# A change to a kernel

A Trainium2 kernel in raw Bass for eight cores. Each change is traced through the code before it is run; then its result is given, and at the end why.

## The inputs

From the reference program:

~~~python
kernel_name = 'mk_seq_preln_d1_jaxref_1024_e7882f'
def setup_inputs(seed: int = 0):
    np.random.seed(seed)
    _w = jnp.asarray
    def _L0_attn_setup():
        import jax, jax.numpy as jnp
        import numpy as np
        import math
        EMBED_DIM = 1024
        NUM_HEADS = 16
        NUM_KV_HEADS = 16
        DEPTH = 12
        HEAD_DIM = EMBED_DIM // NUM_HEADS // 2
        LAMBDA_INIT = 0.8 - 0.6 * math.exp(-0.3 * DEPTH)
        EPS = 1e-05
        THETA = 0.0001
        def rope(q):
            b, s, h, d = q.shape
            pos = jnp.arange(s, dtype=jnp.float32)[:, None]
            freq = 1.0 / THETA ** (2.0 * jnp.arange(d // 2, dtype=jnp.float32) / d)
            ang = pos * freq
            cos = jnp.cos(ang)[None, :, None, :].astype(q.dtype)
            sin = jnp.sin(ang)[None, :, None, :].astype(q.dtype)
            qr = q.reshape(b, s, h, d // 2, 2)
            q0, q1 = (qr[..., 0], qr[..., 1])
            out = jnp.stack([q0 * cos - q1 * sin, q0 * sin + q1 * cos], axis=-1)
            return out.reshape(q.shape)
        key = jax.random.key(seed)
        ks = jax.random.split(key, 10)
        d = EMBED_DIM
        sd = 1.0 / math.sqrt(d)
        return {'x': jax.random.normal(ks[0], (1, 2048, d), dtype=jnp.float32), 'Wq': jax.random.normal(ks[1], (d, d), dtype=jnp.float32) * sd, 'Wk': jax.random.normal(ks[2], (d, d), dtype=jnp.float32) * sd, 'Wv': jax.random.normal(ks[3], (d, d), dtype=jnp.float32) * sd, 'Wo': jax.random.normal(ks[4], (d, d), dtype=jnp.float32) * sd, 'lambda_q1': jax.random.normal(ks[5], (HEAD_DIM,), dtype=jnp.float32) * 0.1, 'lambda_k1': jax.random.normal(ks[6], (HEAD_DIM,), dtype=jnp.float32) * 0.1, 'lambda_q2': jax.random.normal(ks[7], (HEAD_DIM,), dtype=jnp.float32) * 0.1, 'lambda_k2': jax.random.normal(ks[8], (HEAD_DIM,), dtype=jnp.float32) * 0.1, 'subln_g': jnp.ones((2 * HEAD_DIM,), dtype=jnp.float32)}
    _L0_attn_in = _L0_attn_setup()
    def _L0_ffn_setup():
        import jax, jax.numpy as jnp
        import numpy as np
        B, S, D, E = (4, 4096, 1024, 8)
        key = jax.random.key(seed)
        ks = jax.random.split(key, 6)
        scale = 1.0 / np.sqrt(D)
        return {'tokens': jax.random.normal(ks[0], (B, S, D), dtype=jnp.float32), 'gate_w': jax.random.normal(ks[1], (D, E), dtype=jnp.float32) * scale, 'w0': jax.random.normal(ks[2], (D, D), dtype=jnp.float32) * scale, 'b0': jax.random.normal(ks[3], (D,), dtype=jnp.float32) * 0.01, 'w1': jax.random.normal(ks[4], (D, D), dtype=jnp.float32) * scale, 'b1': jax.random.normal(ks[5], (D,), dtype=jnp.float32) * 0.01}
    _L0_ffn_in = _L0_ffn_setup()
    _d = {
        "L0_attn_x": _L0_attn_in["x"],
        "L0_attn_Wq": _L0_attn_in["Wq"],
        "L0_attn_Wk": _L0_attn_in["Wk"],
        "L0_attn_Wv": _L0_attn_in["Wv"],
        "L0_attn_Wo": _L0_attn_in["Wo"],
        "L0_attn_lambda_q1": _L0_attn_in["lambda_q1"],
        "L0_attn_lambda_k1": _L0_attn_in["lambda_k1"],
        "L0_attn_lambda_q2": _L0_attn_in["lambda_q2"],
        "L0_attn_lambda_k2": _L0_attn_in["lambda_k2"],
        "L0_attn_subln_g": _L0_attn_in["subln_g"],
        "L0_ffn_gate_w": _L0_ffn_in["gate_w"],
        "L0_ffn_w0": _L0_ffn_in["w0"],
        "L0_ffn_b0": _L0_ffn_in["b0"],
        "L0_ffn_w1": _L0_ffn_in["w1"],
        "L0_ffn_b1": _L0_ffn_in["b1"],
    }
    _x0 = _d["L0_attn_x"]
    _d["L0_attn_x"] = jax.random.normal(jax.random.fold_in(jax.random.key(seed), 1), (4, 4096, 1024), dtype=_x0.dtype)
    del _x0
    return _d
~~~

## The kernel

This version passes the check below. Parts that the changes do not touch are left out, as marked.

~~~python
import numpy as np
import ml_dtypes
import concourse.bass as bass
import concourse.mybir as mybir
from concourse.bass_utils import run_bass_kernel_spmd
from contextlib import ExitStack
F32 = mybir.dt.float32
BF16 = mybir.dt.bfloat16
AF = mybir.ActivationFunctionType
ALU = mybir.AluOpType
AX = mybir.AxisListType
B, S, D = 4, 4096, 1024
QT = 2048
NT = 32
NCH = 8
LAMBDA_INIT = 0.8 - 0.6 * float(np.exp(-3.6))
EPS = 1e-5
SCALE = float(1.0 / np.sqrt(32.0))
NU = 32
US = 2 * NT
NTL = NU * US
RING = 8
SLOTS = (0, 6, 12, 22, 28, 34, 40, 46, 52, 58)
SS_STEP, NORM_STEP = 18, 20
class Count:
    def __init__(self):
        self.n = 0
    def up(self, by=1):
        self.n += by
        return self.n
def unit(u):
    if u < 16:
        return u // 2, u % 2
    return (u - 16, 2) if u < 24 else (u - 24, 3)
def key_seq(u, m):
    return (u // 2) * 2 + m if u < 16 else 2 * u - 16 + m
def key_end(ks):
    u = 2 * (ks // 2) + 1 if ks < 16 else 16 + (ks - 16) // 2
    return (2 * u + ks % 2 + 1) * NT
def value_seq(u):
    return u // 2 if u < 16 else u - 8
def value_end(vs):
    u = 2 * vs + 1 if vs < 8 else vs + 8
    return (2 * u + 2) * NT
def slot_of(ls):
    for k, at in enumerate(SLOTS):
        if at <= ls < at + 6:
            return k, ls - at
    return None, None
def side_of(u, k):
    if u < 12:
        q, s = u // 4 + 1, (u % 4) * 10 + k
        if s < 16:
            return ("k", q, s // 2, s % 2)
        if s < 24:
            return ("q", q, (s - 16) // 2, s % 2)
        return ("v", q, s - 24)
    for c, u0 in ((0, 16), (1, 20), (2, 25)):
        if u0 <= u < u0 + 4:
            return tail_of(c, (u - u0) * 10 + k)
    return None
def tail_of(c, s):
    if s < 8:
        return ("wo", c, s // 2, s % 2)
    if 9 <= s < 21:
        t, a = (s - 9) // 3, (s - 9) % 3
        return ("g", c, t) if a == 2 else ("t", c, t, a)
    if 21 <= s < 29:
        return ("e", c, 0, (s - 21) // 2, (s - 21) % 2)
    if 31 <= s < 39:
        return ("e", c, 1, (s - 31) // 2, (s - 31) % 2)
    return None
def tail_slot(u, k):
    for c, u0 in ((0, 16), (1, 20), (2, 25)):
        if u0 <= u < u0 + 4:
            return c, (u - u0) * 10 + k
    return None, None
def use_numbers():
    use, rot = {}, {}
    def add(label):
        use[label] = len(use)
        if label[0] in "kq" and label[-1] == 1:
            rot[label[:3]] = len(rot)
    for t in range(NT + 4):
        c, part = t // 4 - 1, t % 4
        if c < 0:
            continue
        if part == 0:
            add(("k", 0, c, 0))
            add(("k", 0, c, 1))
        elif part == 1 and c < 4:
            add(("q", 0, c, 0))
            add(("q", 0, c, 1))
        elif part >= 2:
            add(("v", 0, 2 * c + part - 2))
        if c == 4 and part == 1:
            add(("n", 0, 0))
            add(("n", 0, 2))
    add(("n", 0, 1))
    first = len(use)
    for u in range(NU + 1):
        for ls in range(US):
            k, ph = slot_of(ls)
            if ls == SS_STEP and u >= 1:
                add(("ss", u - 1))
            if ls == NORM_STEP and u < 12 and u % 4:
                add(("n", u // 4 + 1, u % 4 - 1))
            if u < NU and ph == 0 and side_of(u, k):
                add(side_of(u, k))
    last = len(use)
    for s in range(40):
        if tail_of(3, s):
            add(tail_of(3, s))
    return use, rot, first, last
USE, ROT, FIRST_MAIN, FIRST_END = use_numbers()
def stored_all(kind, q, b):
    return 32 * sum(1 for k, r in ROT.items() if k[:2] == (kind, q) and r % 2 == b)
def square_set(q, ev):
    if q == 0:
        return ((0, None), (0, ("n", 0, 0)), (1, None))[ev]
    return ((0, ("n", 0, 1) if q == 1 else ("n", q - 1, 2)),
            (1, ("n", 0, 2) if q == 1 else ("n", q - 1, 1)),
            (0, ("n", q, 0)))[ev]
def build_program():
    nc = bass.Bass("TRN2", target_bir_lowering=False)
    def din(name, shape, dt=F32):
        return nc.dram_tensor(name, shape, dt, kind="ExternalInput").ap()
    def dint(name, shape, dt=BF16):
        return nc.dram_tensor(name, shape, dt, kind="Internal").ap()
    x_d = din("x", [S, D])
    wk_d = din("wk", [D, D])
    wq_d = din("wq", [D, D])
    wv_d = din("wv", [D, D])
# ... lines 134 to 148 left out
    out_d = nc.dram_tensor("out", [QT, D], F32, kind="ExternalOutput").ap()
# ... lines 150 to 155 left out
    def sem(name):
        return st.enter_context(nc.semaphore(name))
    def sb(scope, name, shape, dt):
        return scope.enter_context(nc.sbuf_tensor(name, shape, dt))
    def ps(scope, name, shape, dt):
        return scope.enter_context(nc.psum_tensor(name, shape, dt))
# ... lines 162 to 164 left out
    s_wk = sem("s_wk")
    s_wq = sem("s_wq")
    s_wv = sem("s_wv")
# ... lines 168 to 175 left out
    s_pu = sem("s_pu")
# ... lines 177 to 204 left out
    s_ast = [[sem(f"s_ast{i}_{b}") for b in range(2)] for i in range(4)]
# ... lines 206 to 260 left out
    wk = sb(p1, "wk_s", [128, NCH * 256], BF16)
    wq = sb(p1, "wq_s", [128, NCH * 256], BF16)
    wv = sb(p1, "wv_s", [128, NCH * 256], BF16)
# ... lines 264 to 278 left out
    wo = sb(p2, "wo_s", [128, NCH * D], BF16)
# ... lines 280 to 308 left out
    PRO_BANKS = (psP, psX, psY, psZ, pr[0], pr[1])
    END_BANKS = (psP, pn[0], pn[1], pn[2], pn[3])
    def bank_of(label):
        k = USE[label]
        if k < FIRST_MAIN:
            return PRO_BANKS[k % 6]
        if k < FIRST_END:
            return psP
        return END_BANKS[(k - FIRST_END) % 5]
    def taken_before(label):
        k = USE[label]
        if k < FIRST_MAIN:
            return max(k - 5, 0)
        return k if k < FIRST_END else k - 4
    hT_v = hT.rearrange("p (c t) -> p c t", c=NCH)
    attn_v = attn_s.rearrange("(g p) t -> p g t", p=128)
    def sync_program(sp):
        for dst, src in ((identb, identb_d), (identf, identf_d), (onesblk, onesblk_d),
                         (ones32, ones32_d), (blk8, blk8_d), (gvec, gvec_d)):
            sp.dma_start(out=dst[:, :], in_=src[:, :]).then_inc(s_cst, 16)
        sp.dma_start(out=lamv[:, :], in_=lamv_d[0:1, :].partition_broadcast(128)).then_inc(s_cst, 16)
# ... lines 330 to 339 left out
        def load_keys(u, m):
            ks = key_seq(u, m)
            p = unit(u)[0]
            q, b = p // 2, ks % 3
            if ks == 0:
                sp.wait_ge(s_kz, 2)
            for i in range(2):
                if stored_all("k", q, i) > 0:
                    sp.wait_ge(s_kst[q][i], stored_all("k", q, i))
            if ks >= 3:
                sp.wait_ge(s_smm, key_end(ks - 3))
            for hd in range(2):
                m8 = 4 * (p % 2) + 2 * hd + m
                for e in range(2):
                    r = 64 * hd + 16 * e
                    sp.dma_start(out=Kb[b][r:r + 16, :], in_=K_s[q, e, m8 * 16:m8 * 16 + 16, :]
                                 ).then_inc(s_kld[b], 16)
        def load_values(u):
            vs, p = value_seq(u), unit(u)[0]
            for i in range(2):
                sp.wait_ge(s_vst[p // 2][i], 128)
            if vs >= 2:
                sp.wait_ge(s_satt, value_end(vs - 2))
            sp.dma_start(out=Vb[vs % 2][:, :], in_=V_s[p, :, :]).then_inc(s_vld[vs % 2], 16)
        def load_queries(u):
            p, qc = unit(u)
            q, b = p // 2, u % 3
            for i in range(2):
                if stored_all("q", q, i) > 0:
                    sp.wait_ge(s_qst[q][i], stored_all("q", q, i))
            sp.wait_ge(s_mst, 16 * (q + 1))
            if u >= 3:
                sp.wait_ge(s_smm, US * (u - 2))
            for m in range(2):
                for hd in range(2):
                    m8 = 4 * (p % 2) + 2 * hd + m
                    for e in range(2):
                        r = 64 * hd + 16 * e
                        sp.dma_start(out=Qb[b][m][r:r + 16, :],
                                     in_=Q_s[q, e, m8 * 16:m8 * 16 + 16, qc * 512:qc * 512 + 512]
                                     ).then_inc(s_qld[b], 16)
                    sp.dma_start(out=Qb[b][m][64 * hd + 32:64 * hd + 33, :],
                                 in_=M_s[q, m8:m8 + 1, :]).then_inc(s_qld[b], 16)
        def load_chunk(c):
            for b in range(2):
                if c >= 2 or b == c:
                    sp.wait_ge(s_ast[c][b], 128 if c < 2 else 64)
            if c == 0:
                sp.wait_ge(s_w2, 16)
            else:
                sp.wait_ge(s_pu, USE[("wo", c - 1, 3, 1)] + 1)
            sp.dma_start(out=attT.rearrange("p (g t) -> p g t", g=NCH)[:, :, :],
                         in_=attn_v[:, :, c * 512:(c + 1) * 512]).then_inc(s_atl, 16)
            for t in range(4):
                if c >= 1:
                    sp.wait_ge(s_y, 8 * (c - 1) + 4 + t + 1)
                r = c * 512 + t * 128
                sp.dma_start(out=x1[t][:, :], in_=x_d[r:r + 128, :]).then_inc(s_x1l[t], 16)
        for u in range(NU):
            new = u >= 16 or u % 2 == 0
            if new:
                load_keys(u, 0)
                load_values(u)
            load_queries(u)
            if new:
                load_keys(u, 1)
            if u in (16, 20, 25):
                load_chunk((u - 16) // 4)
        load_chunk(3)
        for t in range(4):
            sp.wait_ge(s_out[t], 64)
    def tensor_program(te):
        te.wait_ge(s_cst, 112)
        def open_use(label):
            if taken_before(label) > 0:
                te.wait_ge(s_pe, taken_before(label))
            return bank_of(label)
        def project(label, lo, hi):
            kind, q = label[0], label[1]
            bank = open_use(label) if lo == 0 else bank_of(label)
            if lo == 0:
                te.wait_ge({"k": s_wk, "q": s_wq, "v": s_wv}[kind], 16 * (q + 1))
            if kind == "v":
                for n in range(2 * lo, 2 * hi):
# ... lines 424 to 438 left out
        def norms(q, ev):
            bank = open_use(("n", q, ev))
            sq = (sqA, sqB)[square_set(q, ev)[0]]
            c0 = 4 if ev == 1 else 0
            te.wait_ge(s_sqv, ROT[("q", q, 3) if ev == 2 else ("k", q, c0 + 3)] + 1)
            for j in range(4):
                mm = te.matmul(bank[32 * j:32 * j + 32, :], blk8[:, :], sq[j][:, :],
                               start=True, stop=True, tile_position=(0, 32 * j),
                               skip_group_check=True)
            mm.then_inc(s_pu, 1)
# ... lines 449 to 508 left out
        def sum_tiles(k):
            n, j = k // NT, k % NT
            if j == 3 and n >= 1:
                te.wait_ge(s_zf, n)
            for q in range(4):
                p0 = (k - 3 + q) % RING * 1024
                for hd in range(2):
                    c0 = 64 * (q % 2) + 32 * hd
                    mm = te.matmul(psZ[c0:c0 + 32, :], ones32[:, :],
                                   pt[:, p0 + hd * 512:p0 + hd * 512 + 512],
                                   start=(j == 3 and q < 2), stop=(j == NT - 1 and q >= 2),
                                   tile_position=(0, c0), skip_group_check=True)
            mm.then_inc(s_zb, 1)
        def sum_squares(u):
            bank = open_use(("ss", u))
            te.wait_ge(s_csq, u + 1)
            te.matmul(bank[:, :], onesblk[:, :], xs[:, :], start=True, stop=True).then_inc(s_pu, 1)
# ... lines 526 to 558 left out
        def expert(label, lo, hi):
# ... lines 560 to 567 left out
            if hi == NCH:
                mm.then_inc(s_pu, 1)
        def side(label, lo, hi):
            kind = label[0]
            if kind in "kqv":
                project(label, lo, hi)
            elif kind == "wo":
                out_proj(label, lo, hi)
            elif kind == "t":
                turn_h2(label, lo, hi)
            elif kind == "g":
                gate(label, lo, hi)
            else:
                expert(label, lo, hi)
        for i in range(NTL + US):
# ... lines 583 to 589 left out
                    sum_tiles(k)
            if u >= 1 and ls == SS_STEP:
                sum_squares(u - 1)
            if u < 12 and u % 4 and ls == NORM_STEP:
                norms(u // 4 + 1, u % 4 - 1)
            slot, ph = slot_of(ls)
            if u < NU and slot is not None and ph < 4 and side_of(u, slot):
                side(side_of(u, slot), 2 * ph, 2 * ph + 2)
        te.wait_ge(s_se, NTL)
        for s in range(40):
            if tail_of(3, s):
                side(tail_of(3, s), 0, NCH)
    def vector_program(ve):
        dv = Count()
        def step(inst):
            inst.then_inc(s_dv, 1)
            ve.wait_ge(s_dv, dv.up())
# ... lines 607 to 626 left out
        def shift(t):
            a, o = t % 4, 2 * (t % 4)
            ve.wait_ge(s_rstd, t + 1)
            ve.tensor_scalar(rst[:, 8 + a:9 + a], mv[:, o:o + 1], rst[:, 4 + a:5 + a], -1.0,
                             op0=ALU.mult, op1=ALU.mult).then_inc(s_nmr, 1)
        def rotate(label):
            kind, q, c, e = label
            bank = bank_of(label)
            r = ROT[label[:3]]
            if q == 0:
                ve.wait_ge(s_tab[c // 2], 32)
            if r >= 1 and e == 0:
                ve.wait_ge(s_rt, r)
            ve.wait_ge(s_pu, USE[label] + 1)
            cs, sn = cosT[:, c * 512:c * 512 + 512], sinT[:, c * 512:c * 512 + 512]
            if e == 0:
                ve.tensor_tensor(tec[:, :], bank[:, :], cs, op=ALU.mult)
                ve.tensor_tensor(tes[:, :], bank[:, :], sn, op=ALU.mult).then_inc(s_pe, 1)
            else:
                ve.tensor_tensor(tos[:, :], bank[:, :], sn, op=ALU.mult)
                ve.tensor_tensor(toc[:, :], bank[:, :], cs, op=ALU.mult).then_inc(s_pe, 1)
# ... lines 648 to 655 left out
        def largest(q, ev):
            label = ("n", q, ev)
            ve.wait_ge(s_pu, USE[label] + 1)
            ve.reduce_max(red[:, :], bank_of(label)[:, :], axis=AX.X).then_inc(s_pe, 1)
            ve.wait_ge(s_pe, USE[label] + 1)
            for j in range(4):
                i = ve.tensor_copy(mx[:, 4 * ev + j:4 * ev + j + 1], red[32 * j:32 * j + 32, :])
            step(i)
        def shift_product():
            ve.reduce_max(mx[:, 12:13], mx[:, 0:8], axis=AX.X)
            step(ve.reduce_max(mx[:, 13:14], mx[:, 8:12], axis=AX.X))
            ve.tensor_tensor(mx[:, 14:15], mx[:, 12:13], mx[:, 13:14], op=ALU.mult).then_inc(s_mp, 1)
        def shift_row(q):
            ve.wait_ge(s_ms, q + 1)
            if q >= 1:
                ve.wait_ge(s_mst, 16 * q)
            ve.tensor_scalar(mrow[:, :], ones8[:, :], mx[0:8, 15:16], -1.0, op0=ALU.mult,
                             op1=ALU.mult).then_inc(s_mr, 1)
# ... lines 674 to 697 left out
        def take_group(n):
            ve.wait_ge(s_satt, (n + 1) * NT)
            step(ve.tensor_copy(xs[:, :], psX[:, :]))
            ve.tensor_tensor(asum[:, :], xs[:, :], psY[:, :], op=ALU.add).then_inc(s_xy, 1)
            ve.wait_ge(s_zb, (n + 1) * NT // 4)
            step(ve.tensor_copy(zc[:, :], psZ[:, :]))
            ve.tensor_tensor(zs[:, :], zc[0:64, :], psZ[64:128, :], op=ALU.add).then_inc(s_zf, 1)
            ve.wait_ge(s_zf, n + 1)
        def invert(part):
            i = ve.reciprocal(zc[0:64, part * 128:part * 128 + 128], zs[:, part * 128:part * 128 + 128])
            if part == 3:
                step(i)
        def spread():
            for part in range(4):
                h0 = 32 * (part // 2)
                i = ve.tensor_copy(zrep[32 * part:32 * part + 32, :], zc[h0:h0 + 32, :])
            step(i)
        def first_map(u):
            ve.wait_ge(s_xy, 2 * u + 1)
            step(ve.tensor_tensor(t1[u % 2][:, :], asum[:, :], zrep[:, :], op=ALU.mult))
# ... lines 718 to 724 left out
        def mean_square(u):
            ve.wait_ge(s_pu, USE[("ss", u)] + 1)
            ve.tensor_scalar(ubuf[:, :], bank_of(("ss", u))[:, :], 1.0 / 64, float(EPS),
                             op0=ALU.mult, op1=ALU.add).then_inc(s_cu, 1)
            ve.wait_ge(s_cu, u + 1)
            ve.nop().then_inc(s_pe, 1)
        def finish_unit(u):
            ve.wait_ge(s_cr, u + 1)
            if u >= 2:
                p, qc = unit(u - 2)
                ve.wait_ge(s_ast[qc][u % 2], 16 * (p + 1 if qc < 2 else p // 2 + 1))
            ve.scalar_tensor_tensor(anbuf[u % 2][:, :], t1[u % 2][:, :], gg[:, 0:1], ubuf[:, :],
                                    op0=ALU.mult, op1=ALU.mult).then_inc(s_can, 1)
        def add_residual(label):
            _, c, t, h = label
            ve.wait_ge(s_pu, USE[label] + 1)
            ve.wait_ge(s_x1l[t], 16 * (c + 1))
            ve.tensor_tensor(x1[t][:, h * 512:h * 512 + 512], bank_of(label)[:, :],
                             x1[t][:, h * 512:h * 512 + 512], op=ALU.add).then_inc(s_pe, 1)
        def keep_turned(label):
            _, c, t, a = label
            ve.wait_ge(s_pu, USE[label] + 1)
            if 4 * c + t >= 2:
                ve.wait_ge(s_h2t, 2 * (4 * c + t - 2) + a + 1)
            ve.tensor_copy(h2f[t % 2][:, a * 512:a * 512 + 512], bank_of(label)[:, :]
                           ).then_inc(s_pe, 1)
        def keep_logits(label):
            _, c, t = label
            ve.wait_ge(s_pu, USE[label] + 1)
            ve.tensor_copy(lg[:, 8 * t:8 * t + 8], bank_of(label)[:, 0:8]).then_inc(s_pe, 1)
        def keep_expert(label):
            _, c, e, t, h = label
            ve.wait_ge(s_pu, USE[label] + 1)
            if e == 0 and c >= 1 and h == 0:
                ve.wait_ge(s_out[t], 16 * c)
            if e == 1:
                ve.wait_ge(s_y, 8 * c + t + 1)
            ve.tensor_tensor(zb[t][:, h * 512:h * 512 + 512], bank_of(label)[:, :],
                             bbc[e][:, h * 512:h * 512 + 512], op=ALU.add).then_inc(s_pe, 1)
        def take(label):
            kind = label[0]
            if kind in "kq":
                rotate(label)
            elif kind == "v":
                keep_values(label)
            elif kind == "wo":
                add_residual(label)
            elif kind == "t":
                keep_turned(label)
            elif kind == "g":
                keep_logits(label)
            else:
                keep_expert(label)
        def stats2(c, t):
            ve.wait_ge(s_pe, USE[("wo", c, t, 1)] + 1)
            ve.bn_stats(bst[:, 0:6], x1[t][:, 0:512])
            step(ve.bn_stats(bst[:, 6:12], x1[t][:, 512:1024]))
            step(ve.bn_aggr(mv[:, 2 * t:2 * t + 2], bst[:, 0:12]))
            if t == 3:
                ve.tensor_scalar(rst[:, 0:4], mv[:, 0:8].rearrange("p (t k) -> p t k", k=2)[:, :, 1],
                                 float(EPS), None, op0=ALU.add).then_inc(s_v2, 1)
        def normalize2(c, t):
            ve.wait_ge(s_r2, c + 1)
            if 4 * c + t >= 2:
                ct = (c, t - 2) if t >= 2 else (c - 1, t + 2)
                ve.wait_ge(s_pu, USE[("t", ct[0], ct[1], 1)] + 1)
            ve.tensor_scalar(h2[t % 2][:, :], x1[t][:, :], mv[:, 2 * t:2 * t + 1], rst[:, 4 + t:5 + t],
                             op0=ALU.subtract, op1=ALU.mult).then_inc(s_h2, 1)
        def first_choice(c):
            lg3 = lg.rearrange("p (t e) -> p t e", e=8)
            ve.wait_ge(s_pe, USE[("g", c, 3)] + 1)
            step(ve.reduce_max(gs[:, 0:4], lg3, axis=AX.X))
            m1 = gs[:, 0:4].unsqueeze(2).to_broadcast([128, 4, 8])
            ve.tensor_tensor(lgd.rearrange("p (t e) -> p t e", e=8)[:, :, :], lg3, m1,
                             op=ALU.subtract).then_inc(s_g1, 1)
            ve.tensor_tensor(gs[:, 4:8], lg3[:, :, 0], gs[:, 0:4], op=ALU.is_equal)
            step(ve.tensor_tensor(lgm.rearrange("p (t e) -> p t e", e=8)[:, :, :], lg3, m1,
                                  op=ALU.is_equal))
            step(ve.scalar_tensor_tensor(lgm[:, :], lgm[:, :], -1e30, lg[:, :], op0=ALU.mult,
                                         op1=ALU.add))
            lgm3 = lgm.rearrange("p (t e) -> p t e", e=8)
            step(ve.reduce_max(gs[:, 8:12], lgm3, axis=AX.X))
            ve.tensor_tensor(gs[:, 12:16], lgm3[:, :, 1], gs[:, 8:12], op=ALU.is_equal)
            ve.tensor_tensor(gs[:, 16:20], gs[:, 8:12], gs[:, 0:4], op=ALU.subtract
                             ).then_inc(s_g2, 1)
        def gate_factors(c):
            ve.wait_ge(s_ge, 2 * c + 2)
            step(ve.reduce_sum(gs[:, 20:24], lgd.rearrange("p (t e) -> p t e", e=8)[:, :, :], axis=AX.X))
            step(ve.reciprocal(gs[:, 24:28], gs[:, 20:24]))
            ve.tensor_tensor(gs[:, 32:36], gs[:, 4:8], gs[:, 24:28], op=ALU.mult)
            step(ve.tensor_tensor(gs[:, 28:32], gs[:, 12:16], gs[:, 40:44], op=ALU.mult))
            step(ve.tensor_tensor(gs[:, 36:40], gs[:, 28:32], gs[:, 24:28], op=ALU.mult))
        def add_expert(c, e, t):
            ve.wait_ge(s_sil, 8 * c + 4 * e + t + 1)
            dst = (x1[t], zb[t])[e]
            ve.scalar_tensor_tensor(dst[:, :], zb[t][:, :], gs[:, 32 + 4 * e + t:33 + 4 * e + t],
                                    x1[t][:, :], op0=ALU.mult, op1=ALU.add).then_inc(s_y, 1)
        def after(c, s):
            if s < 8 and s % 2 == 1:
                stats2(c, s // 2)
            if s >= 8 and s <= 17 and (s - 8) % 3 == 0:
                normalize2(c, (s - 8) // 3)
            if s == 20:
                first_choice(c)
            if s == 22:
                gate_factors(c)
            if s in (29, 39):
                for t in range(4):
                    add_expert(c, (s - 29) // 10, t)
        for i in range(NTL + US):
            u, ls = i // US, i % US
            if ls == 1 and u >= 1:
                take_group(2 * u - 1)
            if ls == 33 and u < NU:
                take_group(2 * u)
            slot, ph = slot_of(ls)
            if u < NU and ph == 3 and side_of(u, slot):
                take(side_of(u, slot))
            if u < NU and ph == 5 and tail_slot(u, slot)[0] is not None:
                after(*tail_slot(u, slot))
            if (ls in (4, 5, 6, 7) and u >= 1) or (ls in (38, 39, 40, 41) and u < NU):
                invert((ls - 4) % 34)
            if (ls == 8 and u >= 1) or (ls == 42 and u < NU):
# ... lines 848 to 851 left out
                first_map(u)
            if ls == SS_STEP and u >= 1:
                mean_square(u - 1)
            if ls == NORM_STEP and u < 12 and u % 4:
                largest(u // 4 + 1, u % 4 - 1)
                if u % 4 == 3:
                    shift_product()
            if ls == 27 and u >= 1:
                finish_unit(u - 1)
            if ls == 28 and u < 12 and u % 4 == 3:
                shift_row(u // 4 + 1)
        for s in range(40):
            if tail_of(3, s):
                take(tail_of(3, s))
            after(3, s)
    def scalar_program(sc):
        sc.wait_ge(s_lam, 1)
# ... lines 869 to 884 left out
        def keep_turned(t):
            sc.wait_ge(s_tr, t + 1)
            sc.copy(hT_v[:, :, t * 128:(t + 1) * 128],
                    trb[t % 2].rearrange("p (c f) -> p c f", c=NCH)[:, :, :]).then_inc(s_ht, 1)
# ... lines 889 to 896 left out
        keep_turned(NT - 1)
        def shift_root(q):
            sc.wait_ge(s_mp, q + 1)
            sc.activation(mx[:, 14:15], mx[:, 14:15], AF.Ln).then_inc(s_ml, 1)
            sc.wait_ge(s_ml, q + 1)
            sc.activation(mx[:, 15:16], mx[:, 14:15], AF.Exp, scale=0.5).then_inc(s_ms, 1)
        def inverse_root(u):
            sc.wait_ge(s_cu, u + 1)
            sc.activation(ubuf[:, :], ubuf[:, :], AF.Ln).then_inc(s_cl, 1)
            sc.wait_ge(s_cl, u + 1)
            sc.activation(ubuf[:, :], ubuf[:, :], AF.Exp, scale=-0.5).then_inc(s_cr, 1)
        def rstd2(c):
            sc.wait_ge(s_v2, c + 1)
            sc.activation(rst[:, 8:12], rst[:, 0:4], AF.Ln).then_inc(s_l2, 1)
            sc.wait_ge(s_l2, c + 1)
            sc.activation(rst[:, 4:8], rst[:, 8:12], AF.Exp, scale=-0.5).then_inc(s_r2, 1)
        def gate_exp(c):
            sc.wait_ge(s_g1, c + 1)
            sc.activation(lgd[:, :], lgd[:, :], AF.Exp).then_inc(s_ge, 1)
            sc.wait_ge(s_g2, c + 1)
            sc.activation(gs[:, 40:44], gs[:, 16:20], AF.Exp).then_inc(s_ge, 1)
        def silu(c, e, t):
            sc.wait_ge(s_pe, USE[("e", c, e, t, 1)] + 1)
            sc.activation(zb[t][:, :], zb[t][:, :], AF.Silu).then_inc(s_sil, 1)
        def between(c, s):
            if s == 8:
                rstd2(c)
            if s == 21:
                gate_exp(c)
            if s in (29, 39):
                for t in range(4):
                    silu(c, (s - 29) // 10, t)
        shift_root(0)
        sc.wait_ge(s_pe, FIRST_MAIN)
        for i in range(NTL + US):
# ... lines 932 to 938 left out
                              AF.Exp, scale=SCALE).then_inc(s_se, 1)
            if ls == 23 and u >= 1:
                inverse_root(u - 1)
            if ls == 25 and u < 12 and u % 4 == 3:
                shift_root(u // 4 + 1)
            slot, ph = slot_of(ls)
            if u < NU and ph == 2 and tail_slot(u, slot)[0] is not None:
                between(*tail_slot(u, slot))
        for s in range(40):
            between(3, s)
    def gpsimd_program(gp):
        def load_weights(q):
            for kind, dst, src, done in (("k", wk, wk_d, s_wk), ("q", wq, wq_d, s_wq),
                                         ("v", wv, wv_d, s_wv)):
                if q >= 1:
                    last = {"k": ("k", q - 1, 7, 1), "q": ("q", q - 1, 3, 1), "v": ("v", q - 1, 15)}
                    gp.wait_ge(s_pu, USE[last[kind]] + 1)
                gp.dma_start(out=dst.rearrange("p (c f) -> p c f", c=NCH)[:, :, :],
                             in_=src.rearrange("(c p) f -> p c f", p=128)[:, :, q * 256:q * 256 + 256]
                             ).then_inc(done, 16)
        load_weights(0)
        for b in range(3):
            gp.memset(Kb[b][:, :], 0.0)
            for m in range(2):
# ... lines 963 to 970 left out
        stored = [None, None]
        def rotate(kind, q, c):
            r = ROT[(kind, q, c)]
            b = r % 2
            done = (s_kst if kind == "k" else s_qst)[q][b]
            gp.wait_ge(s_pe, USE[(kind, q, c, 1)] + 1)
            if stored[b] is not None:
                gp.wait_ge(stored[b][0], stored[b][1])
            gp.tensor_tensor(Est[b][:, :], tec[:, :], tos[:, :], op=ALU.subtract).then_inc(s_re, 1)
            gp.tensor_tensor(Ost[b][:, :], tes[:, :], toc[:, :], op=ALU.add).then_inc(s_rt, 1)
            gp.wait_ge(s_re, r + 1)
            gp.wait_ge(s_rt, r + 1)
            dram = K_s if kind == "k" else Q_s
            for e, src in ((0, Est[b]), (1, Ost[b])):
                gp.dma_start(out=dram[q, e, :, c * 512:c * 512 + 512], in_=src[:, :]
                             ).then_inc(done, 16)
            n = stored[b][1] if stored[b] is not None and stored[b][0] is done else 0
            stored[b] = (done, n + 32)
            ev = 2 if kind == "q" else c // 4
            if c % 4 == 0 and square_set(q, ev)[1]:
                gp.wait_ge(s_pu, USE[square_set(q, ev)[1]] + 1)
            sq = (sqA, sqB)[square_set(q, ev)[0]][c % 4]
            gp.tensor_tensor(sqe[:, :], Est[b][:, :], Est[b][:, :], op=ALU.mult)
            gp.tensor_tensor(sqo[:, :], Ost[b][:, :], Ost[b][:, :], op=ALU.mult).then_inc(s_sqt, 1)
            gp.wait_ge(s_sqt, r + 1)
            gp.tensor_tensor(sq[:, :], sqe[:, :], sqo[:, :], op=ALU.add).then_inc(s_sqv, 1)
            gp.wait_ge(s_sqv, r + 1)
        def store_values(q, vt):
            b = vt % 2
            gp.wait_ge(s_pe, USE[("v", q, vt)] + 1)
            gp.dma_start(out=V_s.rearrange("r p f -> p r f")[:, 2 * q:2 * q + 2, vt * 256:vt * 256 + 256],
                         in_=vst[b].rearrange("p (r f) -> p r f", r=2)[:, :, :]
                         ).then_inc(s_vst[q][b], 16)
        def store_row(q):
            gp.wait_ge(s_mr, q + 1)
            gp.dma_start(out=M_s[q, :, :], in_=mrow[:, :]).then_inc(s_mst, 16)
# ... lines 1007 to 1010 left out
            store_values(0, 2 * c)
            store_values(0, 2 * c + 1)
        store_row(0)
        load_weights(1)
        def store_unit(u):
            p, qc = unit(u)
            gp.wait_ge(s_can, u + 1)
            gp.dma_start(out=attn_s[p * 128:(p + 1) * 128, qc * 512:qc * 512 + 512],
                         in_=anbuf[u % 2][:, :]).then_inc(s_ast[qc][u % 2], 16)
        def load_last_weights():
            gp.wait_ge(s_pe, USE[("v", 3, 15)] + 1)
            for i in range(2):
                gp.wait_ge(s_vst[3][i], 128)
                gp.wait_ge(s_kst[3][i], 128)
                gp.wait_ge(s_qst[3][i], 64)
            gp.wait_ge(s_mst, 64)
            for dst, src in ((wo, wo_d), (wT[0], w0_d), (wT[1], w1_d)):
                gp.dma_start(out=dst.rearrange("p (c f) -> p c f", c=NCH)[:, :, :],
                             in_=src.rearrange("(c p) f -> p c f", p=128)).then_inc(s_w2, 16)
            for dst, src in ((bbc[0], b0_d), (bbc[1], b1_d)):
                gp.dma_start(out=dst[:, :], in_=src[0:1, :].partition_broadcast(128)).then_inc(s_w2, 16)
            gp.dma_start(out=gwf.rearrange("p (c e) -> p c e", c=NCH)[:, :, :],
                         in_=gw_d.rearrange("(c p) e -> p c e", p=128)).then_inc(s_w2, 16)
        def cast_turned(c, t, a):
            gp.wait_ge(s_pe, USE[("t", c, t, a)] + 1)
            if c >= 1 and a == 0:
                gp.wait_ge(s_pu, USE[("e", c - 1, 1, t, 1)] + 1)
            gp.tensor_copy(h2T[t][:, a * 512:a * 512 + 512], h2f[t % 2][:, a * 512:a * 512 + 512]
                           ).then_inc(s_h2t, 1)
        def store_out(c, t):
            r = c * 512 + t * 128
            gp.wait_ge(s_y, 8 * c + 4 + t + 1)
            gp.dma_start(out=out_d[r:r + 128, :], in_=zb[t][:, :]).then_inc(s_out[t], 16)
        for u in range(NU + 1):
            for slot in range(10):
                label = side_of(u, slot) if u < NU else None
                if label and label[0] in "kq" and label[3] == 1:
                    rotate(label[0], label[1], label[2])
                if label and label[0] == "v":
                    store_values(label[1], label[2])
                if label and label[0] == "t":
                    cast_turned(label[1], label[2], label[3])
                if slot == 4 and u >= 1:
                    store_unit(u - 1)
                if slot == 5 and u < 12 and u % 4 == 3:
                    store_row(u // 4 + 1)
                c, s = tail_slot(u, slot)
                if s == 39:
                    for t in range(4):
                        store_out(c, t)
            if u in (3, 7):
                load_weights(u // 4 + 2)
            if u == 11:
                load_last_weights()
        for t in range(4):
            for a in range(2):
# ... lines 1067 to 1071 left out
        def _(sync):
            sync_program(sync)
        @block.tensor
        def _(tensor):
            tensor_program(tensor)
        @block.vector
        def _(vector):
            vector_program(vector)
        @block.scalar
        def _(scalar):
            scalar_program(scalar)
        @block.gpsimd
        def _(gpsimd):
            gpsimd_program(gpsimd)
    st.close()
    return nc
def _rope_tables():
    d = 32
    e = (2.0 * np.arange(d // 2, dtype=np.float32) / np.float32(d)).astype(np.float32)
    freq = (np.float32(1.0) / (np.float32(0.0001) ** e)).astype(np.float32)
    pos = np.arange(S, dtype=np.float32)[:, None]
    ang = (pos * freq[None, :]).astype(np.float32)
    return np.cos(ang).astype(np.float32), np.sin(ang).astype(np.float32)
def _quads(w):
    v = w.reshape(D, 4, 8, 16, 2).transpose(0, 1, 4, 2, 3)
    return np.ascontiguousarray(v.reshape(D, D))
_NC_CACHE = {}
def kernel(L0_attn_x, L0_attn_Wq, L0_attn_Wk, L0_attn_Wv, L0_attn_Wo,
           L0_attn_lambda_q1, L0_attn_lambda_k1, L0_attn_lambda_q2, L0_attn_lambda_k2,
           L0_attn_subln_g, L0_ffn_gate_w, L0_ffn_w0, L0_ffn_b0, L0_ffn_w1, L0_ffn_b1):
    def f32(a):
        return np.ascontiguousarray(np.asarray(a, dtype=np.float32))
# ... lines 1104 to 1108 left out
    shared = {
# ... lines 1110 to 1113 left out
        "gvec": np.tile(f32(L0_attn_subln_g), 2).reshape(128, 1), "lamv": lamv,
# ... lines 1115 to 1117 left out
        "blk8": np.tile(np.kron(np.eye(8, dtype=np.float32), np.ones((16, 1), dtype=np.float32)),
# ... lines 1119 to 1124 left out
    for core in range(8):
        b, qh = core // 2, core % 2
        order = np.concatenate([np.arange(qh * QT, (qh + 1) * QT),
                                np.arange((1 - qh) * QT, (2 - qh) * QT)])
        m = dict(shared)
        m["x"] = np.ascontiguousarray(x[b][order])
        m["cosT"] = np.ascontiguousarray(np.tile(cosT[order].T, (8, 1))).astype(ml_dtypes.bfloat16)
        m["sinT"] = np.ascontiguousarray(np.tile(sinT[order].T, (8, 1))).astype(ml_dtypes.bfloat16)
# ... lines 1133 to 1140 left out
~~~

## The check

Each version is built for the chip and then run in the instruction-level simulator with its race detector on. The run must end, and the outputs must be finite and agree with the reference within bounds. A version can fail by a data race, a semaphore race, a deadlock, NaN or inf, wrong values, a read of memory that it has not written, or a refusal by the build. The simulator fills memory that was never written with NaN and refuses most reads of bytes that still belong to an earlier tile. The race detector takes semaphore waits and drains, with what follows from them, as order. Queue order serves between TensorE's matmuls and transposes, except in the row-tile case below; on another engine it does not order a compute instruction's write after an earlier compute instruction's read, whatever the distance. It also counts as data races, when nothing orders them, two engines on one PSUM bank and 32-partition quadrant, reads included; two matmuls from different row tiles of one tiling mode into one bank and quadrant; and two Pool instructions in which different Q7 cores both read or both write the same 16 partitions, the cores being counted from each operand's start partition. A wait on an engine's compute instruction covers its earlier compute instructions. Most reads of SBUF or PSUM bytes last written under another tensor's name are refused, padding included.

## Change 1, to the kernel above

~~~diff
--- before.py
+++ after.py
@@ -20,7 +20,7 @@
 US = 2 * NT
 NTL = NU * US
 RING = 8
-SLOTS = (0, 6, 12, 22, 28, 34, 40, 46, 52, 58)
+BURSTS = (0, 3, 6, 9, 12, 15, 23, 27, 31, 35, 39, 43, 47, 51, 55, 59)
 SS_STEP, NORM_STEP = 18, 20
 class Count:
     def __init__(self):
@@ -28,53 +28,76 @@
     def up(self, by=1):
         self.n += by
         return self.n
+def unit_order():
+    order = [(p, qc) for p in range(4) for qc in range(3)]
+    order += [(p, qc) for qc in range(2) for p in (4, 5)]
+    order += [(p, qc) for qc in range(2) for p in (6, 7)]
+    order += [(p, 2) for p in range(4, 8)]
+    order += [(p, 3) for p in range(8)]
+    return order
+ORDER = unit_order()
+FRESH = [u == 0 or ORDER[u][0] != ORDER[u - 1][0] for u in range(32)]
+TAIL_AT = (19 * 8, 19 * 8 + 34, 19 * 8 + 68)
+CHUNK_AT = {20: 0, 24: 1, 28: 2}
 def unit(u):
-    if u < 16:
-        return u // 2, u % 2
-    return (u - 16, 2) if u < 24 else (u - 24, 3)
+    return ORDER[u]
+def load_number(u):
+    return sum(FRESH[:u + 1]) - 1
+def last_unit(n):
+    return max(u for u in range(NU) if load_number(u) == n)
 def key_seq(u, m):
-    return (u // 2) * 2 + m if u < 16 else 2 * u - 16 + m
+    return 2 * load_number(u) + m
 def key_end(ks):
-    u = 2 * (ks // 2) + 1 if ks < 16 else 16 + (ks - 16) // 2
-    return (2 * u + ks % 2 + 1) * NT
+    return (2 * last_unit(ks // 2) + ks % 2 + 1) * NT
 def value_seq(u):
-    return u // 2 if u < 16 else u - 8
+    return load_number(u)
 def value_end(vs):
-    u = 2 * vs + 1 if vs < 8 else vs + 8
-    return (2 * u + 2) * NT
-def slot_of(ls):
-    for k, at in enumerate(SLOTS):
-        if at <= ls < at + 6:
-            return k, ls - at
+    return (2 * last_unit(vs) + 2) * NT
+def chunk_stored(qc, b, u):
+    return 16 * sum(1 for v in range(u + 1) if ORDER[v][1] == qc and v % 2 == b)
+def burst_of(ls):
+    return (BURSTS.index(ls) // 2, BURSTS.index(ls) % 2) if ls in BURSTS else (None, None)
+def norm_of(u):
+    if u < 15 and u % 5 in (1, 2, 3):
+        return (u // 5 + 1, u % 5 - 1)
+    return None
+def side_of(u, k):
+    g = 8 * u + k
+    if g < 120:
+        q, s = g // 40 + 1, g % 40
+        if s < 16:
+            return (("k", q, s // 2, s % 2),)
+        if s < 24:
+            return (("q", q, (s - 16) // 2, s % 2),)
+        return (("v", q, s - 24),)
+    for c in range(3):
+        if 0 <= g - TAIL_AT[c] < 34:
+            return tail_of(c, g - TAIL_AT[c])
+    return ()
+def tail_slot(u, k):
+    for c in range(3):
+        if 0 <= 8 * u + k - TAIL_AT[c] < 34:
+            return c, 8 * u + k - TAIL_AT[c]
     return None, None
-def side_of(u, k):
-    if u < 12:
-        q, s = u // 4 + 1, (u % 4) * 10 + k
-        if s < 16:
-            return ("k", q, s // 2, s % 2)
-        if s < 24:
-            return ("q", q, (s - 16) // 2, s % 2)
-        return ("v", q, s - 24)
-    for c, u0 in ((0, 16), (1, 20), (2, 25)):
-        if u0 <= u < u0 + 4:
-            return tail_of(c, (u - u0) * 10 + k)
-    return None
 def tail_of(c, s):
     if s < 8:
-        return ("wo", c, s // 2, s % 2)
-    if 9 <= s < 21:
-        t, a = (s - 9) // 3, (s - 9) % 3
-        return ("g", c, t) if a == 2 else ("t", c, t, a)
-    if 21 <= s < 29:
-        return ("e", c, 0, (s - 21) // 2, (s - 21) % 2)
-    if 31 <= s < 39:
-        return ("e", c, 1, (s - 31) // 2, (s - 31) % 2)
-    return None
-def tail_slot(u, k):
-    for c, u0 in ((0, 16), (1, 20), (2, 25)):
-        if u0 <= u < u0 + 4:
-            return c, (u - u0) * 10 + k
-    return None, None
+        return (("wo", c, s // 2, s % 2),)
+    if 9 <= s < 15:
+        pair = []
+        for h in (2 * (s - 9), 2 * (s - 9) + 1):
+            pair.append(("g", c, h // 3) if h % 3 == 2 else ("t", c, h // 3, h % 3))
+        return tuple(pair)
+    if 15 <= s < 23:
+        return (("e", c, 0, (s - 15) // 2, (s - 15) % 2),)
+    if 24 <= s < 32:
+        return (("e", c, 1, (s - 24) // 2, (s - 24) % 2),)
+    return ()
+def part_of(labels, half):
+    if len(labels) == 2:
+        return labels[half], 0, NCH
+    if len(labels) == 1:
+        return labels[0], 4 * half, 4 * half + 4
+    return None, 0, 0
 def use_numbers():
     use, rot = {}, {}
     def add(label):
@@ -100,17 +123,19 @@
     first = len(use)
     for u in range(NU + 1):
         for ls in range(US):
-            k, ph = slot_of(ls)
+            k, half = burst_of(ls)
             if ls == SS_STEP and u >= 1:
                 add(("ss", u - 1))
-            if ls == NORM_STEP and u < 12 and u % 4:
-                add(("n", u // 4 + 1, u % 4 - 1))
-            if u < NU and ph == 0 and side_of(u, k):
-                add(side_of(u, k))
+            if ls == NORM_STEP and norm_of(u):
+                add(("n",) + norm_of(u))
+            if u < NU and k is not None:
+                label, lo, hi = part_of(side_of(u, k), half)
+                if label and lo == 0:
+                    add(label)
     last = len(use)
-    for s in range(40):
-        if tail_of(3, s):
-            add(tail_of(3, s))
+    for s in range(34):
+        for label in tail_of(3, s):
+            add(label)
     return use, rot, first, last
 USE, ROT, FIRST_MAIN, FIRST_END = use_numbers()
 def stored_all(kind, q, b):
@@ -382,8 +407,7 @@
                                  in_=M_s[q, m8:m8 + 1, :]).then_inc(s_qld[b], 16)
         def load_chunk(c):
             for b in range(2):
-                if c >= 2 or b == c:
-                    sp.wait_ge(s_ast[c][b], 128 if c < 2 else 64)
+                sp.wait_ge(s_ast[c][b], chunk_stored(c, b, NU - 1))
             if c == 0:
                 sp.wait_ge(s_w2, 16)
             else:
@@ -396,15 +420,15 @@
                 r = c * 512 + t * 128
                 sp.dma_start(out=x1[t][:, :], in_=x_d[r:r + 128, :]).then_inc(s_x1l[t], 16)
         for u in range(NU):
-            new = u >= 16 or u % 2 == 0
+            new = FRESH[u]
             if new:
                 load_keys(u, 0)
                 load_values(u)
             load_queries(u)
             if new:
                 load_keys(u, 1)
-            if u in (16, 20, 25):
-                load_chunk((u - 16) // 4)
+            if u in CHUNK_AT:
+                load_chunk(CHUNK_AT[u])
         load_chunk(3)
         for t in range(4):
             sp.wait_ge(s_out[t], 64)
@@ -590,15 +614,17 @@
                     sum_tiles(k)
             if u >= 1 and ls == SS_STEP:
                 sum_squares(u - 1)
-            if u < 12 and u % 4 and ls == NORM_STEP:
-                norms(u // 4 + 1, u % 4 - 1)
-            slot, ph = slot_of(ls)
-            if u < NU and slot is not None and ph < 4 and side_of(u, slot):
-                side(side_of(u, slot), 2 * ph, 2 * ph + 2)
+            if u < NU and ls == NORM_STEP and norm_of(u):
+                norms(norm_of(u)[0], norm_of(u)[1])
+            slot, half = burst_of(ls)
+            if u < NU and slot is not None:
+                label, lo, hi = part_of(side_of(u, slot), half)
+                if label:
+                    side(label, lo, hi)
         te.wait_ge(s_se, NTL)
-        for s in range(40):
-            if tail_of(3, s):
-                side(tail_of(3, s), 0, NCH)
+        for s in range(34):
+            for label in tail_of(3, s):
+                side(label, 0, NCH)
     def vector_program(ve):
         dv = Count()
         def step(inst):
@@ -732,7 +758,7 @@
             ve.wait_ge(s_cr, u + 1)
             if u >= 2:
                 p, qc = unit(u - 2)
-                ve.wait_ge(s_ast[qc][u % 2], 16 * (p + 1 if qc < 2 else p // 2 + 1))
+                ve.wait_ge(s_ast[qc][u % 2], chunk_stored(qc, u % 2, u - 2))
             ve.scalar_tensor_tensor(anbuf[u % 2][:, :], t1[u % 2][:, :], gg[:, 0:1], ubuf[:, :],
                                     op0=ALU.mult, op1=ALU.mult).then_inc(s_can, 1)
         def add_residual(label):
@@ -822,26 +848,31 @@
         def after(c, s):
             if s < 8 and s % 2 == 1:
                 stats2(c, s // 2)
-            if s >= 8 and s <= 17 and (s - 8) % 3 == 0:
-                normalize2(c, (s - 8) // 3)
-            if s == 20:
+            if s == 8:
+                normalize2(c, 0)
+                normalize2(c, 1)
+            if s in (9, 11):
+                normalize2(c, (s - 5) // 2)
+            if s == 15:
                 first_choice(c)
-            if s == 22:
+            if s == 18:
                 gate_factors(c)
-            if s in (29, 39):
+            if s in (23, 32):
                 for t in range(4):
-                    add_expert(c, (s - 29) // 10, t)
+                    add_expert(c, (s - 23) // 9, t)
         for i in range(NTL + US):
             u, ls = i // US, i % US
             if ls == 1 and u >= 1:
                 take_group(2 * u - 1)
             if ls == 33 and u < NU:
                 take_group(2 * u)
-            slot, ph = slot_of(ls)
-            if u < NU and ph == 3 and side_of(u, slot):
-                take(side_of(u, slot))
-            if u < NU and ph == 5 and tail_slot(u, slot)[0] is not None:
-                after(*tail_slot(u, slot))
+            slot, half = burst_of(ls)
+            if u < NU and slot is not None:
+                label, lo, hi = part_of(side_of(u, slot), half)
+                if label and hi == NCH:
+                    take(label)
+                if half == 1 and tail_slot(u, slot)[0] is not None:
+                    after(*tail_slot(u, slot))
             if (ls in (4, 5, 6, 7) and u >= 1) or (ls in (38, 39, 40, 41) and u < NU):
                 invert((ls - 4) % 34)
             if (ls == 8 and u >= 1) or (ls == 42 and u < NU):
@@ -852,17 +883,17 @@
                 first_map(u)
             if ls == SS_STEP and u >= 1:
                 mean_square(u - 1)
-            if ls == NORM_STEP and u < 12 and u % 4:
-                largest(u // 4 + 1, u % 4 - 1)
-                if u % 4 == 3:
+            if u < NU and ls == NORM_STEP and norm_of(u):
+                largest(norm_of(u)[0], norm_of(u)[1])
+                if norm_of(u)[1] == 2:
                     shift_product()
             if ls == 27 and u >= 1:
                 finish_unit(u - 1)
-            if ls == 28 and u < 12 and u % 4 == 3:
-                shift_row(u // 4 + 1)
-        for s in range(40):
-            if tail_of(3, s):
-                take(tail_of(3, s))
+            if ls == 28 and u < NU and norm_of(u) and norm_of(u)[1] == 2:
+                shift_row(norm_of(u)[0])
+        for s in range(34):
+            for label in tail_of(3, s):
+                take(label)
             after(3, s)
     def scalar_program(sc):
         sc.wait_ge(s_lam, 1)
@@ -921,11 +952,11 @@
         def between(c, s):
             if s == 8:
                 rstd2(c)
-            if s == 21:
+            if s == 16:
                 gate_exp(c)
-            if s in (29, 39):
+            if s in (23, 32):
                 for t in range(4):
-                    silu(c, (s - 29) // 10, t)
+                    silu(c, (s - 23) // 9, t)
         shift_root(0)
         sc.wait_ge(s_pe, FIRST_MAIN)
         for i in range(NTL + US):
@@ -939,24 +970,24 @@
                               AF.Exp, scale=SCALE).then_inc(s_se, 1)
             if ls == 23 and u >= 1:
                 inverse_root(u - 1)
-            if ls == 25 and u < 12 and u % 4 == 3:
-                shift_root(u // 4 + 1)
-            slot, ph = slot_of(ls)
-            if u < NU and ph == 2 and tail_slot(u, slot)[0] is not None:
+            if ls == 25 and u < NU and norm_of(u) and norm_of(u)[1] == 2:
+                shift_root(norm_of(u)[0])
+            slot, half = burst_of(ls)
+            if u < NU and half == 0 and tail_slot(u, slot)[0] is not None:
                 between(*tail_slot(u, slot))
-        for s in range(40):
+        for s in range(34):
             between(3, s)
     def gpsimd_program(gp):
-        def load_weights(q):
-            for kind, dst, src, done in (("k", wk, wk_d, s_wk), ("q", wq, wq_d, s_wq),
-                                         ("v", wv, wv_d, s_wv)):
-                if q >= 1:
-                    last = {"k": ("k", q - 1, 7, 1), "q": ("q", q - 1, 3, 1), "v": ("v", q - 1, 15)}
-                    gp.wait_ge(s_pu, USE[last[kind]] + 1)
-                gp.dma_start(out=dst.rearrange("p (c f) -> p c f", c=NCH)[:, :, :],
-                             in_=src.rearrange("(c p) f -> p c f", p=128)[:, :, q * 256:q * 256 + 256]
-                             ).then_inc(done, 16)
-        load_weights(0)
+        def load_weight(kind, q):
+            dst, src, done = {"k": (wk, wk_d, s_wk), "q": (wq, wq_d, s_wq), "v": (wv, wv_d, s_wv)}[kind]
+            if q >= 1:
+                last = {"k": ("k", q - 1, 7, 1), "q": ("q", q - 1, 3, 1), "v": ("v", q - 1, 15)}
+                gp.wait_ge(s_pu, USE[last[kind]] + 1)
+            gp.dma_start(out=dst.rearrange("p (c f) -> p c f", c=NCH)[:, :, :],
+                         in_=src.rearrange("(c p) f -> p c f", p=128)[:, :, q * 256:q * 256 + 256]
+                         ).then_inc(done, 16)
+        for kind in "kqv":
+            load_weight(kind, 0)
         for b in range(3):
             gp.memset(Kb[b][:, :], 0.0)
             for m in range(2):
@@ -1011,7 +1042,8 @@
             store_values(0, 2 * c)
             store_values(0, 2 * c + 1)
         store_row(0)
-        load_weights(1)
+        for kind in "kqv":
+            load_weight(kind, 1)
         def store_unit(u):
             p, qc = unit(u)
             gp.wait_ge(s_can, u + 1)
@@ -1042,25 +1074,25 @@
             gp.wait_ge(s_y, 8 * c + 4 + t + 1)
             gp.dma_start(out=out_d[r:r + 128, :], in_=zb[t][:, :]).then_inc(s_out[t], 16)
         for u in range(NU + 1):
-            for slot in range(10):
-                label = side_of(u, slot) if u < NU else None
-                if label and label[0] in "kq" and label[3] == 1:
-                    rotate(label[0], label[1], label[2])
-                if label and label[0] == "v":
-                    store_values(label[1], label[2])
-                if label and label[0] == "t":
-                    cast_turned(label[1], label[2], label[3])
-                if slot == 4 and u >= 1:
+            for slot in range(8):
+                for label in side_of(u, slot) if u < NU else ():
+                    if label[0] in "kq" and label[3] == 1:
+                        rotate(label[0], label[1], label[2])
+                    if label[0] == "v":
+                        store_values(label[1], label[2])
+                    if label[0] == "t":
+                        cast_turned(label[1], label[2], label[3])
+                if slot == 3 and u >= 1:
                     store_unit(u - 1)
-                if slot == 5 and u < 12 and u % 4 == 3:
-                    store_row(u // 4 + 1)
+                if slot == 4 and u < NU and norm_of(u) and norm_of(u)[1] == 2:
+                    store_row(norm_of(u)[0])
                 c, s = tail_slot(u, slot)
-                if s == 39:
+                if s == 33:
                     for t in range(4):
                         store_out(c, t)
-            if u in (3, 7):
-                load_weights(u // 4 + 2)
-            if u == 11:
+            if u < 10 and u % 5 in (1, 2, 4):
+                load_weight({1: "k", 2: "q", 4: "v"}[u % 5], u // 5 + 2)
+            if u == 14:
                 load_last_weights()
         for t in range(4):
             for a in range(2):
~~~

### Trace

1. The diff in order.
- `SLOTS` becomes `BURSTS`, 16 values of ls: 8 slots a unit, two halves each.
- `unit_order`, `FRESH`, `load_number`, `last_unit`: new unit order. They feed `key_seq`, `key_end`, `value_seq`, `value_end` (Kb, Vb, s_smm, s_satt).
- `chunk_stored`: s_ast counts. `norm_of`: which units carry norms.
- `side_of`, `tail_of`, `tail_slot`, `part_of`: tuples of labels; tails of 34 slots at `TAIL_AT`.
- `use_numbers`: USE and ROT, so psP order and the s_pu/s_pe values.
- sync: s_ast waits in `load_chunk`, `FRESH`, `CHUNK_AT` (attT, x1, s_atl, s_x1l).
- tensor, vector, scalar: burst dispatch and the new numbers in `after` and `between`.
- gpsimd: `load_weight` per kind, store slots 3 and 4, `store_out` at s == 33, `load_last_weights` at u == 14.

2. Unit order. Units 0–11 are pairs 0–3 with qc 0, 1, 2. Units 12–15 are (4,0),(5,0),(4,1),(5,1). Units 16–19 are (6,0),(7,0),(6,1),(7,1). Units 20–23 are pairs 4–7 with qc 2, and 24–31 are pairs 0–7 with qc 3. All 32 appear once. Fresh units: 0, 3, 6, 9, then every unit from 12 on: 24 loads. `load_number(19)` = 11, `load_number(20)` = 12.

3. Are projections ready for their first reader? Quad q+1 occupies g = 40q to 40q+39, five units. Quad 1 fills units 0–4 and pair 2 starts at unit 6. Quad 2 fills 5–9, pair 4 starts at 12. Quad 3 fills 10–14, pair 6 starts at 16. Loads wait on s_kst, s_qst, s_vst and s_mst in any case. The norms fall on u%5 = 1, 2, 3: the k chunks 0–3 end in the first unit, 4–7 in the second, q in the third. Each norm therefore comes one unit after its squares. These places hold.

4. Does the use numbering match the order of issue on psP? Tensor issues, at one ls, `sum_squares`, then `norms`, then `side`; `use_numbers` adds "ss", "n", side in that order. A one-label slot holds psP between its halves: (0,3), (6,9), (12,15), (23,27) and so on. Steps 18 and 20 lie between 15 and 23, so no foreign use enters an open group. A two-label slot gives each label a whole half with lo == 0 and hi == NCH. Vector takes at the second half of a slot, or each half of a pair, in the same order. Consistent.

5. Weights. End of u=1: `load_weight("k", 2)` waits for ("k",1,7,1), g = 15, unit 1 slot 7. End of u=2: q, waiting g = 23, unit 2 slot 7. End of u=4: v, g = 39, unit 4 slot 7. Units 6, 7, 9 repeat it for quad 3. `project` for quad 2 begins in unit 5 and waits `16 * (q + 1)`. `load_last_weights` after u=14 waits for ("v",3,15), g = 119, unit 14 slot 7, and s_mst 64, whose last `store_row(3)` is at unit 13. The waits are all on earlier work.

6. The s_ast counts. For chunk 0 the units are 0, 3, 6, 9, 12, 13, 16, 17: parity 0 has 0, 6, 12, 16 and parity 1 has 3, 9, 13, 17, so 64 each. `finish_unit(u)` waits `chunk_stored(qc, u % 2, u - 2)`, the exact number through u-2, so stores on one parity stay serial. The first chunk's last store is unit 17, issued by gpsimd in unit 18 slot 3 after `finish_unit(17)` at ls 27 of unit 18. Chunk 0 is thus on its way to DRAM before unit 19.

7. Kb reuse. `load_keys(u,1)` with ks = 2L+1 overwrites ks 2L-2, which is map 0 of load L-1, live to the first half of its last unit. `key_end` gives `(2 * last_unit + m + 1) * NT`, which covers it. Safe for data; its cost is when the sync queue may go on.

8. When does sync reach `load_chunk(0)`? `CHUNK_AT` is `{20: 0, 24: 1, 28: 2}`, and the call stands after `load_keys(u, 1)` of the same u. At u = 20:
- `load_keys(20,0)`: ks = 24, waits `key_end(21)`: load 10, last unit 18, (36+1+1)·32 = 1216.
- `load_values(20)`: vs = 12, waits s_satt ≥ `value_end(10)` = 1216.
- `load_queries(20)`: s_smm ≥ 64·18 = 1152.
- `load_keys(20,1)`: ks = 25, waits `key_end(22)`: load 11, last unit 19, m 0, (38+0+1)·32 = 1248.

s_smm counts one per score tile, as `US * (u - 2)` shows. Unit 19 begins at tile 1216, so 1248 means tiles through ls 31 of unit 19. Only then are attT and x1 for chunk 0 requested.

9. When does the tail want them? `TAIL_AT[0]` = 152 = unit 19 slot 0. Slot 0 carries ("wo",0,0,0), halves at ls 0 and 3; slot 1 carries ("wo",0,0,1), opened at ls 6 of unit 19. `out_proj` is left out, so its own wait on s_atl is not relied on. Vector's `add_residual` is printed: at ls 3 of unit 19 it does `ve.wait_ge(s_x1l[t], 16 * (c + 1))`, with t = 0, c = 0, so 16. The only printed increment of s_x1l is in `load_chunk`, so vector stops there until step 8's 1248 is reached.

10. Can tensor reach 1248 meanwhile? At ls 6 of unit 19 it calls for ("wo",0,0,1). `open_use` (used by every visible user of psP; `out_proj` needs the bank likewise) waits s_pe ≥ `taken_before` = k in the main part, which is met only once ("wo",0,0,0) has been taken by the stuck `add_residual`. If the unseen `out_proj` skipped that wait, other stops remain: `sum_squares(18)` at ls 18 is printed, calls `open_use`, and needs s_pe from later vector work. So tensor cannot pass ls 18 of unit 19, about tile 1235, short of 1248. A lookahead in the unseen `score_tile` would have to be a dozen or more tiles, against a pt ring of 8 and eight PSUM banks.

11. So sync waits on tensor's tile 1247, tensor waits on vector's take, and vector waits on sync's x1 load. In the earlier code `load_chunk(0)` at u = 16 followed a wait of 31·32, half a unit before the tail at unit 16; here the call sits one unit after the tail begins.

12. The other chunks. Chunk 1: call at u = 24 after s_smm ≥ 47·32, which is ls 31 of unit 23; its tail starts at 186 = unit 23 slot 2, ls 12. The same cycle would recur. Chunk 2: 55·32 is ls 31 of unit 27, tail at 220 = unit 27 slot 4, ls 31; that one is just met if the score at ls 31 is issued ahead of the burst, a line left out.

13. Weighing. Units 0–18 show no unordered access in the printed lines, and nothing new asks the builder for space or an odd operand. The circular wait at unit 19 closes on every schedule, since each of its three waits is on a queue that issues in program order. The forecast is that the run stops in unit 19 with sync, tensor and vector waiting on each other.

Verdict before the run: it deadlocks (chance of passing: 4 in 100).

### Result

The version deadlocked.

~~~text
DeadlockException: Deadlock detected!
simulate(): machine quiescent with 5 timeline(s) still parked — deadlock:
  Core 0: PE waits for SP, SP waits for PE.
  Core 0: PE is stuck at I-18434 (EventSemaphore, just before kernel.py:557): s_atl (Sem184) is 0 and must be >= 16. SP I-681 (DMACopy, kernel.py:415) would add 16, but comes 28 instructions after I-653, where SP is stuck; 3 more instructions would add to it.
  Core 0: SP is stuck at I-653 (EventSemaphore, just before kernel.py:388): s_satt (Sem166) is 1215 and must be >= 1216. PE I-18448 (Matmult, kernel.py:527) would add 1, but comes 14 instructions after I-18434, where PE is stuck; 832 more instructions would add to it.
  Core 0: DVE is stuck at I-31906 (EventSemaphore, just before kernel.py:726): s_satt (Sem166) is 1215 and must be >= 1216. PE I-18448 (Matmult, kernel.py:527) would add 1, but comes 14 instructions after I-18434, where PE is stuck; 832 more instructions would add to it.
  Core 0: PL is stuck at I-39330 (EventSemaphore, just before kernel.py:1050): s_can (Sem174) is 18 and must be >= 19. DVE I-31961 (TensorScalarPtr, kernel.py:762) would add 1, but comes 55 instructions after I-31906, where DVE is stuck; 13 more instructions would add to it.
  Core 0: ACT is stuck at I-36451 (EventSemaphore, just before kernel.py:969): s_smm (Sem164) is 1217 and must be >= 1218. PE I-18443 (Matmult, kernel.py:512) would add 1, but comes 9 instructions after I-18434, where PE is stuck; 830 more instructions would add to it.
~~~

## Trying a fix

Steps 8 to 11 find this cycle. SP already stops in `load_values(20)`, with s_satt 1215 of 1216, before requesting chunk 0; PE waits for its s_atl 16. `CHUNK_AT` must place each request one unit earlier, which also mends chunks 1 and 2 of step 12.

~~~diff
--- before.py
+++ after.py
@@ -39,5 +39,5 @@
 FRESH = [u == 0 or ORDER[u][0] != ORDER[u - 1][0] for u in range(32)]
 TAIL_AT = (19 * 8, 19 * 8 + 34, 19 * 8 + 68)
-CHUNK_AT = {20: 0, 24: 1, 28: 2}
+CHUNK_AT = {19: 0, 23: 1, 27: 2}
 def unit(u):
     return ORDER[u]
~~~

Before the calls sync now needs only s_smm 1184, 1440 and 1696, each half a unit before the tail's unit. Chunk 0's last s_ast store falls in unit 18. The s_y waits end at ls 3 of unit 23 and ls 15 of unit 27, before the tails at ls 12 and 31; the next unit's loads queue behind them, still in time. No count changes. The main risk is a fault later in the tails that the deadlock hid. Chance of passing: 85 in 100.

The patched version passed the check.

The run confirms that moving the three requests one unit earlier lets the tails start and the program end; the patched version was not run on a chip. This cures the fault and keeps the reordering, adding no wait. No run tested the moves to 23 and 27 alone. The forecast's "needs only s_smm" is too narrow: `load_values` also needs s_satt 1152, 1408 and 1664, all reached in time. "Steps 8 to 11 find this cycle" is too broad: steps 9 to 11 describe another cycle, as shown below. "Must place each request one unit earlier" and "mends" go too far for chunk 2. Once the score of ls 31 comes before the burst, its old request at u = 28 gets its s_smm count in time.

## Why change 1 failed

A queue issues in order and stops at an unmet wait, so a load inherits every wait ahead of it; the code and the message both show this. Before the change, units 16, 20 and 25 held both a tail's start and its chunk's request. The change starts the tails in units 19, 23 and 27 but leaves the requests to units 20, 24 and 28. Chunk 0's request therefore stands behind a wait for s_satt 1216, which PE can meet only after the point where it waits for that chunk. A chip would be harmed too, since the Trainium skill's debugging page gives unsatisfiable semaphore waits as a cause of hangs. Not run on a chip.

The trace in hindsight. The forecast of a deadlock in unit 19 was right. Step 8, with the tail's start from step 9, decided it.

Step 9, "vector stops there until step 8's 1248 is reached", is false. DVE stops earlier, at ls 1, in `take_group(37)`, on s_satt. Step 10 repeats the error with "the stuck `add_residual`".

Step 11, "sync waits on tensor's tile 1247, tensor waits on vector's take, and vector waits on sync's x1 load", is false. SP stops in `load_values(20)`, at a wait that step 8 had listed, and PE waits on SP directly. Step 13 repeats the error with "each of its three waits" and "sync, tensor and vector waiting on each other": the cycle has two waits, SP's and PE's, and DVE is only parked behind PE.

PE's s_atl wait is in a left-out part. Step 10 bounded tensor at ls 18 without it, while PE stopped in slot 0, with s_smm at 1217. The score of ls 0 therefore preceded the burst, which favours step 12's reading of chunk 2. Its chunk 1 cycle was not run; the patched version moves that call to 23.

To carry over. When units are reordered and a load's place in a queue is a constant, list every wait ahead of that load on its queue and check that each count can be reached without work that stands behind a consumer's wait for the load. The earliest unmet wait closes the cycle, which need not be the largest count.
